# EfficientViT-style multi-scale ReLU linear attention with projection, batch norm and residual

A Trainium2 kernel in raw Bass, and a series of changes to it. Each change is traced through the code, then its result is given.

The kernel runs four phases: weight preparation, the qkv projection, a grouped aggregation convolution, and an output phase that normalises q, projects it, applies batch norm and adds x. Most matrix products use three passes over high and low F32R halves, which are made on ScalarE, VectorE and GpSimd. In the output phase each batch has 8 chunks of 512 pixels, handled as 4 pairs indexed by `J`; sync loads q into a ring of four `qraw` buffers and x into two half-image buffers `xy`. GpSimd adds the projected result into `xy` in place and stores each half from its own DMA queue. Every hand-over is a counted semaphore: `s_x` for loads, `s_out` for stores, `s_n` for normalised tiles, `s_add` for residual additions.

## The inputs

The reference program's inputs, by name, type and shape:

~~~text
x: float32 [16, 256, 64, 64]
L0_conv_w_qkv: float32 [768, 256]
L0_conv_w_dw: float32 [768, 1, 5, 5]
L0_conv_w_pw: float32 [768, 8]
L0_conv_w_proj: float32 [256, 512]
L0_conv_bn_gamma: float32 [256]
L0_conv_bn_beta: float32 [256]
L0_conv_bn_mean: float32 [256]
L0_conv_bn_var: float32 [256]
~~~

## The kernel

This version passes the check below. Parts that the changes do not touch are left out, as marked.

~~~python
from contextlib import ExitStack
import concourse.bass as bass
from concourse import mybir
F32 = mybir.dt.float32
F32R = mybir.dt.float32r
ALU = mybir.AluOpType
ACT = mybir.ActivationFunctionType
AX_X = mybir.AxisListType.X
P = 128
C = 256
H = W = 64
NPIX = H * W
DIM = 8
HEADS = C // DIM
KT = C // P
PATCH = 4
NPL = PATCH * PATCH
NB = H // PATCH
PLANE = NB * NB
GS = NB + 1
GRID = GS * GS
STG = NPL * GRID
TAPS = 5
PADK = 11
KROW = DIM * PADK * PADK
RWIN = KROW - 3 * PADK - 3
BANK = 512
HT = P // DIM
PARTS = 3
EPS = 1e-15
BN_EPS = 1e-5
class Mem:
    def __init__(self, nc, ctx):
        self.nc, self.ctx = nc, ctx
    def sb(self, name, shape, dt=F32):
        return self.ctx.enter_context(self.nc.sbuf_tensor(name, shape, dt))
    def ps(self, name, shape=(P, BANK)):
        return self.ctx.enter_context(self.nc.psum_tensor(name, list(shape), F32))
    def sem(self, name):
        return self.ctx.enter_context(self.nc.semaphore(name))
def split_passes(hi_w, lo_w, hi_x, lo_x):
    return ((hi_w, hi_x), (lo_w, hi_x), (hi_w, lo_x))
def phase0_weights(nc, keep, w_qkv, w_dw, w_pw, w_proj, bn_gamma, bn_beta, bn_mean, bn_var, kern_d):
    G = PARTS * HEADS
    with ExitStack() as ctx:
# ... lines 46 to 68 left out
        def source(job):
            kind, a, b = job
            return wq_nat[:, a, b * P:(b + 1) * P] if kind == "q" else wp_nat[:, b, a * P:(a + 1) * P]
        def target(job, which):
            kind, a, b = job
            if kind == "q":
                return keep[f"wq_{which}"][:, b, a * P:(a + 1) * P]
            return keep[f"wp_{which}"][:, a, b * P:(b + 1) * P]
        with nc.Block() as block:
# ... lines 78 to 90 left out
            def _(act):
# ... lines 92 to 98 left out
                for n, job in enumerate(jobs):
                    act.wait_ge(s_tp, n + 1)
                    nc.scalar.activation(target(job, "hi"), ps[n % 4][:, 0:P], ACT.Copy).then_inc(s_hi, 1)
            @block.vector
            def _(dve):
# ... lines 104 to 162 left out
            def _(pe):
                pe.wait_ge(s_w, 16 * (PARTS * KT + 1))
                pe.wait_ge(s_mask, 5)
                for n, job in enumerate(jobs):
                    if n >= 4:
                        pe.wait_ge(s_lo, n - 3)
                    nc.tensor.transpose(ps[n % 4][:, 0:P], source(job), keep["ident"][:]).then_inc(s_tp, 1)
def phase1_qkv(nc, keep, x_d, grid_d, q_d, n_batch):
    TILES = PARTS * KT
    NBK = NPIX // BANK
    NT = TILES * NBK
    UNITS = STG // (2 * P)
    assert (KT * UNITS) % 4 == 0 and STG - UNITS * 2 * P <= GS
    with ExitStack() as ctx:
# ... lines 177 to 189 left out
        ps_vk = [m.ps(f"ps_vk{i}") for i in range(KT)]
        s_x = m.sem("x_loaded")
        s_zero = m.sem("borders_zeroed")
        s_xh = m.sem("xh_made")
# ... lines 194 to 205 left out
        LOADS = 16 * KT
        def x_view(kt, yo):
            v = xraw[:, kt, :].rearrange("p (by yo bx xo) -> p yo xo by bx", yo=PATCH, by=NB, bx=NB)
            return v[:, yo]
        def x_target(buf, kt, yo):
            return buf[:, kt, yo * PATCH:(yo + 1) * PATCH, :].rearrange("p a (b c) -> p a b c", c=NB)
        def shifted(j, bank):
            yo, xo = bank // 2, 2 * (bank % 2)
            yi, xi = (yo + 2) % PATCH, (xo + 2) % PATCH
            y0, x0 = int(yo >= 2), int(xo >= 2)
            return stage[j][:, yi * PATCH + xi:yi * PATCH + xi + 2, y0:y0 + NB, x0:x0 + NB]
        def planes(ap):
            return ap.rearrange("p (a b c) -> p a b c", b=NB, c=NB)
        def staged_wait(eng, b, n):
            eng.wait_ge(s_ev[n % 2], b * (NT // 2) + n // 2 + 2)
        def unit_tile(j, u, t):
            at = (2 * u + t) * P
            return stage[j][:].rearrange("p a b c -> p (a b c)")[:, at:at + P]
        def slot(half, u):
            return (half * UNITS + u) % 4
        with nc.Block() as block:
            @block.sync
            def _(sp):
                def load_x(b):
                    for kt in range(KT):
                        sp.dma_start(xraw[:, kt, :], x_d[b, kt * P:(kt + 1) * P, :]).then_inc(s_x, 16)
                def stores(b):
                    for t in range(TILES):
# ... lines 234 to 245 left out
                sp.sem_inc(s_qst, 16)
                load_x(0)
                sp.wait_ge(s_zero, PARTS)
                with sp.Fori(0, n_batch - 1) as b:
                    sp.wait_ge(s_xh, b * (KT * PATCH) + KT * PATCH)
                    sp.wait_ge(s_xl, b * (KT * PATCH) + KT * PATCH)
                    load_x(b + 1)
                    stores(b)
                stores(n_batch - 1)
# ... lines 255 to 258 left out
            def _(act):
                def split_hi(b, yo):
                    act.wait_ge(s_x, b * LOADS + LOADS)
                    for kt in range(KT):
                        nc.scalar.activation(x_target(xh, kt, yo), x_view(kt, yo), ACT.Copy).then_inc(s_xh, 1)
                def body(b, last):
                    for t in range(TILES):
# ... lines 266 to 271 left out
                        for bank in range(0, NBK, 2):
                            n = t * NBK + bank
                            act.wait_ge(s_mm, b * NT + n + 1)
                            nc.scalar.activation(shifted(j, bank), planes(ps_qkv[0][:]),
                                                 ACT.Copy).then_inc(s_ev[0], 1)
                            if t == TILES - 1 and not last:
                                yo = bank // 2
                                act.wait_ge(s_mm, b * NT + n + 2)
# ... lines 280 to 282 left out
                def chunk_hi(b, half):
                    for u in range(UNITS):
                        k = (b * KT + half) * UNITS + u
                        act.wait_ge(s_tp, k + 1)
                        act.wait_ge(s_vk, k + 1)
                        nc.scalar.activation(kh[:, slot(half, u)], ps_t[slot(half, u)][:, 0:2 * P].rearrange(
                            "p (a b) -> p a b", a=2), ACT.Relu)
                        nc.scalar.activation(vh[:, slot(half, u), :, 0:P], ps_t[slot(half, u)][:, 2 * P:].rearrange(
                            "p (a b) -> p a b", a=2), ACT.Copy).then_inc(s_th, 1)
                act.sem_inc(s_ev[0], 1)
                for yo in range(PATCH):
# ... lines 294 to 299 left out
                def split_lo(b, yo):
                    pool.wait_ge(s_xh, b * (KT * PATCH) + KT * (yo + 1))
                    for kt in range(KT):
                        nc.gpsimd.tensor_tensor(x_target(xl, kt, yo), x_view(kt, yo),
                                                x_target(xh, kt, yo).bitcast(F32), ALU.subtract).then_inc(s_xl, 1)
# ... lines 305 to 360 left out
            def _(pe):
                def tile_banks(b, t):
                    for bank in range(NBK):
                        n = t * NBK + bank
                        if t == 0 and bank % 2 == 0:
                            yo = bank // 2
                            pe.wait_ge(s_xh, b * (KT * PATCH) + KT * (yo + 1))
# ... lines 368 to 379 left out
                def chunk(b, half):
                    for step in range(UNITS + 2):
# ... lines 382 to 394 left out
                        if step >= 2:
# ... lines 396 to 399 left out
                            for t in range(2):
                                ks, vs = (kh[:, slot(half, u), t], kl[:, slot(half, u), t]), (vh[:, slot(half, u), t], vl[:, slot(half, u), t])
                                for i, (w, mv) in enumerate(split_passes(ks[0], ks[1], vs[0], vs[1])):
                                    last = nc.tensor.matmul(
                                        ps_vk[half][:, 0:P + 2], w, mv, start=(u == 0 and t == 0 and i == 0),
                                        stop=(u == UNITS - 1 and t == 1 and i == 2))
                            last.then_inc(s_vk, 1)
                pe.sem_inc(s_vk, 4)
# ... lines 408 to 413 left out
def kept(nc, ctx, n_batch):
    m = Mem(nc, ctx)
    return {
        "wp_hi": m.sb("wp_hi", [P, 2 * KT, C], F32R), "wp_lo": m.sb("wp_lo", [P, 2 * KT, C], F32R),
        "ident": m.sb("ident", [P, P]), "headmask": m.sb("headmask", [P, HT]),
        "planemask": m.sb("planemask", [P, NPL]), "dimsel": m.sb("dimsel", [P, P]),
        "bn_scale": m.sb("bn_scale", [P, KT]), "bn_bias": m.sb("bn_bias", [P, KT]),
        "eps": m.sb("eps", [P, 1]),
        "vk_a": m.sb("vk_a", [P, n_batch, KT, DIM + 1]),
    }
def phase2_agg(nc, keep, kern_d, grid_d, q_d, n_batch, n_heads):
    NPAIR = n_batch // 2
    SLOTS = PARTS * NPAIR
    UNITS = 2 * NPAIR
    CH = 4
    CHUNKS = PARTS * n_batch // CH
    RING = 3
    PART = (1, 2, 0)
    assert n_batch % CH == 0 and SLOTS % RING == 0 and CHUNKS % RING == 0
    with ExitStack() as ctx:
        m = Mem(nc, ctx)
# ... lines 435 to 439 left out
        bl = [m.sb(f"band_lo{jj}", [P, 4, DIM, PATCH, PATCH], F32R) for jj in range(PARTS)]
        kvf = [m.sb(f"kv_agg{i}", [P, BANK]) for i in range(2)]
        qf = [m.sb(f"q_agg{i}", [P, 2, PLANE]) for i in range(2)]
        kth = m.sb("kt_hi", [P, NPAIR, 4, P], F32R)
# ... lines 444 to 466 left out
        def quadrants(jj):
            w = win[jj][:].rearrange("p (o u w) -> p o u w", o=DIM, u=PADK)
            for a in range(2):
                for b in range(2):
                    us = slice(4 * a + 3, 4 * a - 1 if a else None, -1)
                    ws = slice(4 * b + 3, 4 * b - 1 if b else None, -1)
                    yield 2 * a + b, w[:, :, us, ws]
        with nc.Block() as block:
            @block.sync
            def _(sp):
                def load_grid(h, c):
                    jj, part = c * CH // n_batch, c % (n_batch // CH)
                    sp.wait_ge(s_gl, h * SLOTS + 2 * c + 2)
                    row = (h + PART[jj] * HEADS) * DIM
                    src = grid_d[part * CH:(part + 1) * CH, bass.ds(row, DIM), :]
                    sp.dma_start(xin[c % RING][:].rearrange("p b y x -> p b (y x)"),
                                 src.rearrange("b i (k n) -> (i k) b n", n=GRID)).then_inc(s_in[c % RING], 16)
                def load_window(h, jj):
                    for yi in range(PATCH):
                        for xi in range(PATCH):
                            at = yi * PADK + xi
                            sp.dma_start(win[jj][yi * PATCH + xi:P:NPL, 0:RWIN],
                                         kern_d[h * PARTS + PART[jj], :, at:at + RWIN]).then_inc(s_win[jj], 16)
                def body(h, last):
                    for c in range(CHUNKS):
                        load_grid(h, c)
                        for jj in range(PARTS):
                            if c == min((jj + 1) * CHUNKS // PARTS, CHUNKS - 1) and not last:
                                sp.wait_ge(s_band, h * PARTS + jj + 1)
                                load_window(h + 1, jj)
# ... lines 497 to 502 left out
            def _(pool):
                def band_lo(h, jj):
                    pool.wait_ge(s_bhi, h * PARTS + jj + 1)
                    for n, taps in quadrants(jj):
                        last = nc.gpsimd.tensor_tensor(bl[jj][:, n], taps, bh[jj][:, n].bitcast(F32),
                                                       ALU.subtract)
                    last.then_inc(s_band, 1)
                def grid_lo(h, s):
                    pool.wait_ge(s_gh, h * SLOTS + s + 1)
                    s = s % SLOTS
                    c, half = s // 2, s % 2
                    nc.gpsimd.tensor_tensor(
                        gl[s % RING][:].rearrange("p b y x -> p (b y x)"),
                        xin[c % RING][:, 2 * half:2 * half + 2].rearrange("p b y x -> p (b y x)"),
                        gh[s % RING][:].rearrange("p b y x -> p (b y x)").bitcast(F32),
                        ALU.subtract).then_inc(s_gl, 1)
                def body(h, last):
                    for s in range(SLOTS):
                        if s + 2 < SLOTS or not last:
                            grid_lo(h, s + 2)
                        if s == 1:
                            band_lo(h, 2)
                        for jj in (0, 1):
                            if s == (jj + 1) * NPAIR and not last:
                                band_lo(h + 1, jj)
                pool.sem_inc(s_gl, 2 * RING)
# ... lines 529 to 538 left out
            def _(dve):
                def grid_hi(h, s):
                    dve.wait_ge(s_conv, h * SLOTS + s + 1)
                    wrap, s = s // SLOTS, s % SLOTS
                    c, half = s // 2, s % 2
                    dve.wait_ge(s_in[c % RING], (h + wrap) * (16 * CHUNKS // RING) + 16 * (c // RING + 1))
                    nc.vector.tensor_copy(gh[s % RING][:].rearrange("p b y x -> p (b y x)"),
                                          xin[c % RING][:, 2 * half:2 * half + 2].rearrange("p b y x -> p (b y x)")
                                          ).then_inc(s_gh, 1)
                def band_hi(h, jj):
                    dve.wait_ge(s_win[jj], h * (16 * NPL) + 16 * NPL)
                    for n, taps in quadrants(jj):
                        last = nc.vector.tensor_copy(bh[jj][:, n], taps)
                    last.then_inc(s_bhi, 1)
                def unit_lo(h, u):
                    pair = u % NPAIR
                    dve.wait_ge(s_th, h * UNITS + u + 1)
                    src = ps_t[u % 2][:].rearrange("p (a n) -> p a n", n=P)
                    if u < NPAIR:
                        hi, lo = kth[:, pair], ktl[:, pair]
                    else:
                        hi, lo = vth[:, pair % 2, :, 0:P], vtl[:, pair % 2, :, 0:P]
                    nc.vector.tensor_tensor(lo, src, hi.bitcast(F32), ALU.subtract).then_inc(s_tl, 1)
# ... lines 562 to 576 left out
                def body(h, last):
                    for s in range(SLOTS):
                        if s + 2 < SLOTS or not last:
                            grid_hi(h, s + 2)
                        if s == 1:
                            dve.wait_ge(s_conv, h * SLOTS + 3)
                            band_hi(h, 2)
                        for jj in (0, 1):
                            if s == (jj + 1) * NPAIR and not last:
                                dve.wait_ge(s_conv, h * SLOTS + (jj + 1) * NPAIR + 3)
                                band_hi(h + 1, jj)
# ... lines 588 to 601 left out
            def _(act):
                def read_conv(h, s):
                    jj, pair = s // NPAIR, s % NPAIR
                    act.wait_ge(s_conv, h * SLOTS + s + 4)
                    if jj < 2:
                        act.wait_ge(s_tp, h * UNITS + s + 1)
                        nc.scalar.activation(kvf[s % 2][:], ps_c[s % RING][:],
                                             ACT.Relu if jj == 0 else ACT.Copy).then_inc(s_ev, 1)
                    else:
                        act.wait_ge(s_qst[pair % 2], h * (16 * NPAIR // 2) + 16 * (pair // 2 + 1))
                        nc.scalar.activation(qf[pair % 2][:].rearrange("p b n -> p (b n)"), ps_c[s % RING][:],
                                             ACT.Relu).then_inc(s_ev, 1)
                def store_q(h, pair):
                    act.wait_ge(s_ev, h * SLOTS + 2 * NPAIR + pair + 4)
                    dst = q_d[2 * pair:2 * pair + 2, bass.ds(C + h * DIM, DIM), :]
                    act.dma_start(dst.rearrange("b o (k n) -> (o k) b n", n=PLANE),
                                  qf[pair % 2][:]).then_inc(s_qst[pair % 2], 16)
                def unit_hi(h, u):
# ... lines 620 to 625 left out
                    else:
                        act.wait_ge(s_vk, h * NPAIR + pair - 1 + NPAIR)
                        dst = vth[:, pair % 2, :, 0:P]
                    nc.scalar.activation(dst, src, ACT.Copy).then_inc(s_th, 1)
                def body(h):
                    for s in range(SLOTS):
                        read_conv(h, s)
                        if 1 <= s <= UNITS:
                            unit_hi(h, s - 1)
                        if s > 2 * NPAIR:
                            store_q(h, s - 2 * NPAIR - 1)
                    store_q(h, NPAIR - 1)
# ... lines 638 to 645 left out
            def _(pe):
                def conv(h, s):
# ... lines 648 to 653 left out
                    for a in range(2):
                        for b in range(2):
                            ws = [v[jj][:, 2 * a + b].rearrange("p o y x -> p (o y x)") for v in (bh, bl)]
                            xs = [v[s % RING][:, :, a:a + NB, b:b + NB] for v in (gh, gl)]
                            for w, mv in split_passes(ws[0], ws[1], xs[0], xs[1]):
                                last = nc.tensor.matmul(ps_c[s % RING][:], w, mv, start=(k == 0), stop=(k == 11))
                                k += 1
                    last.then_inc(s_conv, 1)
                def transposes(h, u):
                    pe.wait_ge(s_ev, h * SLOTS + u + 4)
                    pe.wait_ge(s_tl, h * UNITS + u + 1)
                    for t in range(4):
                        last = nc.tensor.transpose(ps_t[u % 2][:, t * P:(t + 1) * P],
                                                   kvf[u % 2][:, t * P:(t + 1) * P], keep["ident"][:])
                    last.then_inc(s_tp, 1)
# ... lines 669 to 677 left out
                                last = nc.tensor.matmul(ps_vk[pair % 2][:, b * (P + 2):(b + 1) * (P + 2)],
                                                        w, mv, start=(k == 0), stop=(k == 5))
                                k += 1
                    last.then_inc(s_vk, 1)
                pe.sem_inc(s_conv, RING)
                pe.sem_inc(s_tp, 2)
                pe.sem_inc(s_vk, NPAIR)
                pe.wait_ge(s_one, 2)
                with pe.Fori(0, n_heads) as h:
                    for s in range(SLOTS):
                        conv(h, s)
                        if 1 <= s <= UNITS:
                            transposes(h, s - 1)
                        if NPAIR + 2 <= s < 2 * NPAIR + 2:
                            vk(h, s - NPAIR - 2)
def phase3_out(nc, keep, x_d, q_d, out_d, n_batch):
    T = 2 * KT
    CHUNKS = NPIX // BANK
    PAIRS = CHUNKS // 2
    NH2 = 2 * HEADS
    RING = 4
    HALF = CHUNKS // 2
    with ExitStack() as ctx:
        m = Mem(nc, ctx)
        qraw = [m.sb(f"q_raw{i}", [P, T, BANK]) for i in range(RING)]
        qh = [m.sb(f"q_hi{i}", [P, T, BANK], F32R) for i in range(2)]
        ql = [m.sb(f"q_lo{i}", [P, T, BANK], F32R) for i in range(2)]
        qn = [m.sb(f"q_norm{i}", [P, BANK]) for i in range(T)]
        nh = [m.sb(f"q_norm_hi{i}", [P, T, BANK], F32R) for i in range(2)]
        nl = [m.sb(f"q_norm_lo{i}", [P, T, BANK], F32R) for i in range(2)]
        xy = [m.sb(f"x_half{i}", [P, KT, NPIX // 2]) for i in range(2)]
        ybn = [m.sb(f"y_bn{i}", [P, BANK]) for i in range(2)]
        mth = [m.sb(f"mt_hi{i}", [P, T, C], F32R) for i in range(2)]
        mtl = [m.sb(f"mt_lo{i}", [P, T, C], F32R) for i in range(2)]
        sdh = m.sb("sden_hi", [P, T, 3 * NH2], F32R)
        sdl = m.sb("sden_lo", [P, T, 3 * NH2], F32R)
        sd = m.sb("sden", [P, T, HT])
        vkd = m.sb("vk_diag", [P, T, P])
        vkh = m.sb("vk_t_hi", [P, T, P], F32R)
        vkl = m.sb("vk_t_lo", [P, T, P], F32R)
        den = m.sb("den", [P, BANK])
        rec = [m.sb(f"rec_hl{i}", [P, BANK], F32R) for i in range(2)]
        spread_f = vkd
        spread = m.sb("spread", [P, T, P], F32R)
        ps_den = m.ps("ps_den")
        ps_r = [m.ps(f"ps_rec{i}") for i in range(2)]
        ps_y = [m.ps(f"ps_y{i}") for i in range(KT)]
        ps_p = [m.ps(f"ps_prep{i}") for i in range(2)]
        s_q = [m.sem(f"q_raw{i}_loaded") for i in range(RING)]
        s_x = [m.sem(f"x_half{i}_loaded") for i in range(2)]
        s_out = [m.sem(f"y_half{i}_stored") for i in range(2)]
        s_c = m.sem("spread_step")
        s_z = m.sem("sden_zeroed")
        s_qh = m.sem("q_hi_made")
        s_ql = m.sem("q_lo_made")
# ... lines 733 to 735 left out
        s_rh = m.sem("rec_hi_made")
        s_rl = m.sem("rec_lo_made")
        s_r = m.sem("rec_spread")
        s_n = m.sem("q_norm_made")
        s_nh = m.sem("q_norm_hi_made")
        s_nl = m.sem("q_norm_lo_made")
        s_y = m.sem("y_made")
        s_bn = m.sem("y_bn_made")
        s_add = m.sem("y_added")
        s_p1 = m.sem("prep_sums_made")
        s_p2 = m.sem("prep_diag_made")
        s_sf = m.sem("prep_sden_made")
        s_sh = m.sem("prep_sden_hi_made")
        s_sl = m.sem("prep_sden_lo_made")
        s_p3 = m.sem("prep_transposed")
        s_p4 = m.sem("prep_vk_hi_made")
        s_p5 = m.sem("prep_vk_lo_made")
        s_p6 = m.sem("prep_mt_made")
        s_p7 = m.sem("prep_mt_hi_made")
        s_p8 = m.sem("prep_mt_lo_made")
        def stored_half(buf, half, kt):
            v = buf[kt * P:(kt + 1) * P, :].rearrange("p (by yo x) -> p by yo x", yo=PATCH, x=W)
            return v[:, :, 2 * half:2 * half + 2, :]
        def chunk_of_half(g, kt, c):
            yo, xo = (c // 2) % 2, 2 * (c % 2)
            v = xy[g][:, kt, :].rearrange("p (by yo bx xo) -> p yo xo by bx", yo=2, by=NB, bx=NB)
            return v[:, yo, xo:xo + 2]
        def heads_mask(n):
            return keep["headmask"][:].rearrange("p (h a) -> p h a", a=1).broadcast_to([P, HT, n])
        def by_batch(eng, body):
            with eng.Fori(0, n_batch // 2 - 1) as i:
                body(i * 2, False, 0)
                body(i * 2 + 1, False, 1)
            body(n_batch - 2, False, 0)
            body(n_batch - 1, True, 1)
        with nc.Block() as block:
            @block.sync
            def _(sp):
                def load_q(b, c):
                    sp.wait_ge(s_n, (b * CHUNKS + c - RING + 1) * T + 2)
                    src = q_d[b, :, c * BANK:(c + 1) * BANK].rearrange("(t p) n -> p t n", p=P)
                    sp.dma_start(qraw[c % RING][:], src).then_inc(s_q[c % RING], 16)
                def load_x(b, half):
                    for kt in range(KT):
                        sp.dma_start(xy[half][:, kt, :].rearrange("p (by yo x) -> p by yo x", by=NB, yo=2),
                                     stored_half(x_d[b], half, kt)).then_inc(s_x[half], 16)
                def body(b, last, par):
                    for J in range(PAIRS):
                        for c in (2 * J + RING, 2 * J + RING + 1):
                            if c < CHUNKS:
                                load_q(b, c)
                            elif not last:
                                load_q(b + 1, c - CHUNKS)
                        if J >= PAIRS // 2 and not last:
                            half = J - PAIRS // 2
                            sp.wait_ge(s_out[half], b * (16 * KT) + 16 * KT)
                            load_x(b + 1, half)
                for c in range(RING):
                    src = q_d[0, :, c * BANK:(c + 1) * BANK].rearrange("(t p) n -> p t n", p=P)
                    sp.dma_start(qraw[c][:], src).then_inc(s_q[c], 16)
                for half in range(2):
                    load_x(0, half)
                by_batch(sp, body)
            def raw_loaded(eng, b, c):
                eng.wait_ge(s_q[c % RING], b * (16 * CHUNKS // RING) + 16 * (c // RING + 1))
            @block.gpsimd
            def _(pool):
                def q_lo(b, c):
                    for t in range(T):
                        pool.wait_ge(s_qh, (b * CHUNKS + c) * T + t + 1)
                        nc.gpsimd.tensor_tensor(ql[c % 2][:, t], qraw[c % RING][:, t],
                                                qh[c % 2][:, t].bitcast(F32), ALU.subtract).then_inc(s_ql, 1)
                def add_x(b, c):
                    for kt in range(KT):
                        half = c // HALF
                        pool.wait_ge(s_x[half], b * (16 * KT) + 16 * KT)
                        pool.wait_ge(s_bn, (b * CHUNKS + c) * KT + kt + 3)
                        v = chunk_of_half(half, kt, c)
                        nc.gpsimd.tensor_tensor(v, ybn[kt][:].rearrange("p (a b c) -> p a b c", a=2, b=NB),
                                                v, ALU.add).then_inc(s_add, 1)
                def store(b, half):
                    pool.wait_ge(s_add, (b * CHUNKS + (half + 1) * HALF) * KT + 2)
                    for kt in range(KT):
                        pool.dma_start(stored_half(out_d[b], half, kt),
                                       xy[half][:, kt, :].rearrange("p (by yo x) -> p by yo x", by=NB, yo=2)
                                       ).then_inc(s_out[half], 16)
                def body(b, last, par):
                    for J in range(PAIRS):
                        for k in range(2):
                            c = 2 * J + RING + k
                            if c < CHUNKS or not last:
                                q_lo(b, c)
                            add_x(b, 2 * J + k)
                        if J % 2:
                            store(b, J // 2)
# ... lines 831 to 839 left out
                    last.then_inc(s_c, 1)
                for c in range(4):
                    q_lo(0, c)
                by_batch(pool, body)
                for h in range(2):
                    pool.wait_ge(s_out[h], 16 * KT * n_batch)
            @block.scalar
            def _(act):
                def q_hi(b, c):
                    act.wait_ge(s_den, b * PAIRS + c // 2 + 1)
                    raw_loaded(act, b, c)
                    for t in range(T):
                        nc.scalar.activation(qh[c % 2][:, t], qraw[c % RING][:, t], ACT.Copy).then_inc(s_qh, 1)
                def den_eps(b, J):
                    act.wait_ge(s_den, b * PAIRS + J + 2)
                    act.wait_ge(s_rl, (b * PAIRS + J) * 2 + 1)
                    nc.scalar.activation(den[:], ps_den[:], ACT.Identity, bias=keep["eps"][:]).then_inc(s_de, 1)
                def rec_hi(b, J):
                    act.wait_ge(s_rc, b * PAIRS + J + 1)
                    act.wait_ge(s_r, (b * PAIRS + J) * (2 * T) + 1)
                    for k in range(2):
                        at = slice(k * NH2, (k + 1) * NH2)
                        nc.scalar.activation(rec[k][at, :], den[at, :], ACT.Copy).then_inc(s_rh, 1)
                def norm_hi(b, c, t):
                    if t == 0:
                        act.wait_ge(s_y, (b * CHUNKS + c) * KT + 2)
                    act.wait_ge(s_n, (b * CHUNKS + c) * T + t + 3)
                    nc.scalar.activation(nh[c % 2][:, t], qn[t][:], ACT.Copy).then_inc(s_nh, 1)
                def bn(b, c, kts):
                    for kt in kts:
                        act.wait_ge(s_y, (b * CHUNKS + c) * KT + kt + 5)
                        act.wait_ge(s_add, (b * CHUNKS + c) * KT + kt + 1)
                        nc.scalar.activation(ybn[kt][:], ps_y[kt][:], ACT.Identity,
                                             bias=keep["bn_bias"][:, kt:kt + 1],
                                             scale=keep["bn_scale"][:, kt:kt + 1]).then_inc(s_bn, 1)
                def vk_hi(b):
                    act.wait_ge(s_p3, b + 1)
                    nc.scalar.activation(vkh[:].rearrange("p t n -> p (t n)"), ps_p[1][:],
                                         ACT.Copy).then_inc(s_p4, 1)
                def mt_hi(b, par, bank):
                    act.wait_ge(s_p6, b * 2 + bank + 1)
                    nc.scalar.activation(mth[par][:, 2 * bank:2 * bank + 2, :].rearrange("p t n -> p (t n)"),
                                         ps_p[bank][:], ACT.Copy).then_inc(s_p7, 1)
                def body(b, last, par):
                    for J in range(PAIRS):
                        for t in range(T):
                            norm_hi(b, 2 * J + 1, t)
                        ahead = J + 1 < PAIRS or not last
                        more = 2 * J + RING < CHUNKS or not last
                        if ahead:
                            den_eps(b, J + 1)
                        if more:
                            q_hi(b, 2 * J + RING)
                        bn(b, 2 * J, (0,))
                        if more:
# ... lines 895 to 899 left out
                            for t in range(T):
                                norm_hi(b, 2 * J + 2, t)
                        bn(b, 2 * J + 1, range(KT))
                        if J == 1 and not last:
                            vk_hi(b + 1)
                        if J == 2 and not last:
                            for bank in range(2):
                                mt_hi(b + 1, 1 - par, bank)
                act.sem_inc(s_bn, 2)
                for k in range(2):
                    q_hi(0, k)
                vk_hi(0)
                for bank in range(2):
                    mt_hi(0, 0, bank)
                den_eps(0, 0)
                rec_hi(0, 0)
                for k in range(2):
                    q_hi(0, 2 + k)
                for t in range(T):
                    norm_hi(0, 0, t)
                by_batch(act, body)
            @block.vector
            def _(dve):
                def norms(b, c):
                    n = (b * CHUNKS + c) * T
                    def product(t):
                        dve.wait_ge(s_r, n + t + 2)
                        nc.vector.tensor_tensor(qn[t][:], qraw[c % RING][:, t], ps_r[t % 2][:],
                                                ALU.mult).then_inc(s_n, 1)
                    def low(t):
                        dve.wait_ge(s_nh, n + t + 1)
                        nc.vector.tensor_tensor(nl[c % 2][:, t], qn[t][:], nh[c % 2][:, t].bitcast(F32),
                                                ALU.subtract).then_inc(s_nl, 1)
                    product(0)
                    for t in range(1, T):
                        product(t)
                        low(t - 1)
                    low(T - 1)
                def invert(b, J):
                    dve.wait_ge(s_de, b * PAIRS + J + 1)
                    nc.vector.reciprocal(den[:], den[:]).then_inc(s_rc, 1)
                    for k in range(2):
                        at, other = slice(k * NH2, (k + 1) * NH2), slice((1 - k) * NH2, (2 - k) * NH2)
                        dve.wait_ge(s_rh, (b * PAIRS + J) * 2 + k + 1)
                        nc.vector.tensor_tensor(rec[k][other, :], den[at, :], rec[k][at, :].bitcast(F32),
                                                ALU.subtract).then_inc(s_rl, 1)
                def prep_diag(b):
                    dve.wait_ge(s_p1, b + 1)
                    sums = ps_p[0][:, 0:KT * HT * (DIM + 1)].rearrange("p (t h e) -> p t h e", t=KT, h=HT)
                    for t in range(T):
                        if t < KT:
                            vk = keep["vk_a"][:, bass.ds(b, 1), t, 0:DIM].broadcast_to([P, HT, DIM])
                        else:
                            vk = sums[:, t - KT, :, 0:DIM]
                        last = nc.vector.tensor_tensor(vkd[:, t].rearrange("p (h e) -> p h e", e=DIM), vk,
                                                       heads_mask(DIM), ALU.mult)
                    last.then_inc(s_p2, 1)
                    for t in range(T):
                        if t < KT:
# ... lines 959 to 976 left out
                def vk_lo(b):
                    dve.wait_ge(s_p4, b + 1)
                    nc.vector.tensor_tensor(vkl[:].rearrange("p t n -> p (t n)"), ps_p[1][:],
                                            vkh[:].rearrange("p t n -> p (t n)").bitcast(F32),
                                            ALU.subtract).then_inc(s_p5, 1)
                def mt_lo(b, par, bank):
                    dve.wait_ge(s_p7, b * 2 + bank + 1)
                    hi, lo = (v[par][:, 2 * bank:2 * bank + 2, :].rearrange("p t n -> p (t n)")
                              for v in (mth, mtl))
                    nc.vector.tensor_tensor(lo, ps_p[bank][:], hi.bitcast(F32), ALU.subtract).then_inc(s_p8, 1)
                def body(b, last, par):
                    for J in range(PAIRS):
                        norms(b, 2 * J + 1)
                        if J + 1 < PAIRS or not last:
                            invert(b, J + 1)
                            if J == PAIRS - 2 and not last:
                                prep_sden(b + 1)
                            norms(b, 2 * J + 2)
                        if not last:
                            if J == 0:
                                prep_diag(b + 1)
# ... lines 998 to 1003 left out
                dve.sem_inc(s_n, 2)
                nc.vector.memset(qn[0][:], 0.0).then_inc(s_z, 1)
                dve.wait_ge(s_z, 1)
                zeros = qn[0][:, 0:3 * NH2].rearrange("p (t n) -> p t n", t=1).broadcast_to([P, T, 3 * NH2])
                for v in (sdh, sdl):
                    nc.vector.tensor_copy(v[:], zeros).then_inc(s_z, 1)
# ... lines 1010 to 1022 left out
            def _(pe):
                def den_tile(b, J, t):
                    pe.wait_ge(s_ql, (b * CHUNKS + 2 * J + 1) * T + t + 1)
                    for k in range(2):
                        cols = slice(NH2, 3 * NH2) if k == 0 else slice(0, 2 * NH2)
                        ws = (sdh[:, t, cols], sdl[:, t, cols])
                        for i, (w, mv) in enumerate(split_passes(ws[0], ws[1], qh[k][:, t], ql[k][:, t])):
                            last = nc.tensor.matmul(ps_den[:], w, mv, start=(t == 0 and k == 0 and i == 0),
                                                    stop=(t == T - 1 and k == 1 and i == 2))
                    if t == T - 1:
                        last.then_inc(s_den, 1)
                def den_start(b, J):
                    if J == 0:
                        pe.wait_ge(s_sl, b + 1)
                def spread_rec(b, c, t):
                    if t == 0:
                        pe.wait_ge(s_rl, b * CHUNKS + c + 2)
                    pe.wait_ge(s_n, (b * CHUNKS + c) * T + t + 1)
                    nc.tensor.matmul(ps_r[t % 2][:], spread[:, t], rec[c % 2][:], start=True,
                                     stop=True).then_inc(s_r, 1)
                def project(b, c, par, between):
                    if c == 0:
                        pe.wait_ge(s_p8, b * 2 + 2)
                    for kt in range(KT):
                        pe.wait_ge(s_bn, (b * CHUNKS + c) * KT + kt + 1)
                        for t in range(T):
                            if kt == 0:
                                pe.wait_ge(s_nl, (b * CHUNKS + c) * T + t + 1)
                            ws = [v[par][:, t, kt * P:(kt + 1) * P] for v in (mth, mtl)]
                            for i, (w, mv) in enumerate(split_passes(ws[0], ws[1], nh[c % 2][:, t],
                                                                     nl[c % 2][:, t])):
                                last = nc.tensor.matmul(ps_y[kt][:], w, mv, start=(t == 0 and i == 0),
                                                        stop=(t == T - 1 and i == 2))
                            if t == T - 1:
                                last.then_inc(s_y, 1)
                            if t % 2:
                                between(kt * 2 + t // 2)
                def prep_sums(b):
                    for t in range(KT):
                        n = HT * (DIM + 1)
                        src = keep["vk_b"][:, bass.ds(b, 1), t * HT:(t + 1) * HT, :]
                        last = nc.tensor.matmul(ps_p[0][:, t * n:(t + 1) * n], keep["dimsel"][:],
                                                src.rearrange("p a h e -> p (a h e)"), start=True, stop=True)
                    last.then_inc(s_p1, 1)
                def prep_transposes(b):
                    pe.wait_ge(s_p2, b + 1)
                    for t in range(T):
                        last = nc.tensor.transpose(ps_p[1][:, t * P:(t + 1) * P], vkd[:, t], keep["ident"][:])
                    last.then_inc(s_p3, 1)
# ... lines 1072 to 1081 left out
                def body(b, last, par):
                    for J in range(PAIRS):
                        ahead = J + 1 < PAIRS or not last
                        if J + 1 < PAIRS:
                            nb, nJ = b, J + 1
                        else:
                            nb, nJ = b + 1, 0
                        if ahead:
                            den_start(nb, nJ)
                            pe.wait_ge(s_de, b * PAIRS + J + 1)
                        for t in range(T):
                            if ahead:
                                den_tile(nb, nJ, t)
                            spread_rec(b, 2 * J + 1, t)
                        project(b, 2 * J, par, lambda n: None)
                        if not last:
                            if J == 0:
                                pe.wait_ge(s_p8, b * 2 + 2)
# ... lines 1100 to 1119 left out
def kernel_body(nc, x, w_qkv, w_dw, w_pw, w_proj, bn_gamma, bn_beta, bn_mean, bn_var, out):
    n_batch = x.shape[0]
    grid_d = nc.dram_tensor("grid", [n_batch, PARTS * C, STG], F32, kind="Internal").ap()
    q_d = nc.dram_tensor("relu_q", [n_batch, 2 * C, NPIX], F32, kind="Internal").ap()
    kern_d = nc.dram_tensor("kernels", [PARTS * HEADS, DIM, KROW], F32, kind="Internal").ap()
    x_d = x.rearrange("b c h w -> b c (h w)")
    out_d = out.rearrange("b c h w -> b c (h w)")
    with ExitStack() as ctx:
        keep = kept(nc, ctx, n_batch)
        with ExitStack() as own:
# ... lines 1130 to 1132 left out
            phase0_weights(nc, keep, w_qkv, w_dw, w_pw, w_proj, bn_gamma, bn_beta, bn_mean, bn_var, kern_d)
            phase1_qkv(nc, keep, x_d, grid_d, q_d, n_batch)
        keep["vk_b"] = Mem(nc, ctx).sb("vk_b", [P, n_batch, HEADS, DIM + 1])
        phase2_agg(nc, keep, kern_d, grid_d, q_d, n_batch, HEADS)
        phase3_out(nc, keep, x_d, q_d, out_d, n_batch)
_INS = ["x", "L0_conv_w_qkv", "L0_conv_w_dw", "L0_conv_w_pw", "L0_conv_w_proj", "L0_conv_bn_gamma",
        "L0_conv_bn_beta", "L0_conv_bn_mean", "L0_conv_bn_var"]
def kernel(**inputs):
# ... lines 1141 to 1146 left out
    for name in _INS:
        a = _np.ascontiguousarray(inputs[name])
        arrays[f"in_{name}"] = a
        args.append(nc.dram_tensor(f"in_{name}", a.shape, _mybir.dt.from_np(a.dtype), kind="ExternalInput").ap())
    args.append(nc.dram_tensor("out_0", inputs["x"].shape, _mybir.dt.float32, kind="ExternalOutput").ap())
    kernel_body(nc, *args)
    r = _run(nc, [arrays], core_ids=[0])
    return r.results[0]["out_0"]
~~~

## The check

Each version is built for the chip and then run in the instruction-level simulator with its race detector on. The run must end, and the outputs must be finite and agree with the reference within bounds. A version can fail by a data race (a PSUM bank conflict among them), a semaphore race, a deadlock, NaN or inf, wrong values, a read of memory that it has not written, or a refusal by the build. The simulator fills memory that was never written with NaN and refuses most reads of bytes that still belong to an earlier tile.

## Change 1, to the kernel above

~~~diff
--- before.py
+++ after.py
@@ -760,6 +760,8 @@
             yo, xo = (c // 2) % 2, 2 * (c % 2)
             v = xy[g][:, kt, :].rearrange("p (by yo bx xo) -> p yo xo by bx", yo=2, by=NB, bx=NB)
             return v[:, yo, xo:xo + 2]
+        def norm_slot(c, t):
+            return (t + c % 2) % 3
         def heads_mask(n):
             return keep["headmask"][:].rearrange("p (h a) -> p h a", a=1).broadcast_to([P, HT, n])
         def by_batch(eng, body):
@@ -776,6 +778,7 @@
                     src = q_d[b, :, c * BANK:(c + 1) * BANK].rearrange("(t p) n -> p t n", p=P)
                     sp.dma_start(qraw[c % RING][:], src).then_inc(s_q[c % RING], 16)
                 def load_x(b, half):
+                    sp.wait_ge(s_out[half], b * (16 * KT))
                     for kt in range(KT):
                         sp.dma_start(xy[half][:, kt, :].rearrange("p (by yo x) -> p by yo x", by=NB, yo=2),
                                      stored_half(x_d[b], half, kt)).then_inc(s_x[half], 16)
@@ -786,15 +789,16 @@
                                 load_q(b, c)
                             elif not last:
                                 load_q(b + 1, c - CHUNKS)
-                        if J >= PAIRS // 2 and not last:
-                            half = J - PAIRS // 2
-                            sp.wait_ge(s_out[half], b * (16 * KT) + 16 * KT)
-                            load_x(b + 1, half)
+                        if J == 0:
+                            load_x(b, 1)
+                        if J == 2 and not last:
+                            load_x(b + 1, 0)
                 for c in range(RING):
                     src = q_d[0, :, c * BANK:(c + 1) * BANK].rearrange("(t p) n -> p t n", p=P)
                     sp.dma_start(qraw[c][:], src).then_inc(s_q[c], 16)
-                for half in range(2):
-                    load_x(0, half)
+                for kt in range(KT):
+                    sp.dma_start(xy[0][:, kt, :].rearrange("p (by yo x) -> p by yo x", by=NB, yo=2),
+                                 stored_half(x_d[0], 0, kt)).then_inc(s_x[0], 16)
                 by_batch(sp, body)
             def raw_loaded(eng, b, c):
                 eng.wait_ge(s_q[c % RING], b * (16 * CHUNKS // RING) + 16 * (c // RING + 1))
~~~

The change defines norm_slot, adds an s_out[half] wait to load_x, loads only xy[0] before the loop, and issues load_x(b, 1) at J == 0 and load_x(b + 1, 0) at J == 2. Two things are to be checked: whether each load_x into xy[half] starts only after the previous store from it has completed, and whether sp's waits on s_out always end, given what store needs from load_q.

`store` issues KT = 2 DMAs of 16 counts, so `s_out[half]` grows by 32 per batch. `load_x(b, 1)` waits for 32·b and `load_x(b + 1, 0)` for 32·(b + 1). No later store can supply these counts, because `add_x` must first see the awaited load in `s_x[half]`. Each load therefore follows the completed store of the batch before, and that store had waited on `s_add` for the in-place additions. The prologue DMAs and `load_x(0, 1)` meet buffers that no store uses yet. Each half is loaded once per batch, as `b * (16 * KT) + 16 * KT` expects.

On pool, `store(b, 0)` ends J == 1, behind `q_lo(b, 6)` and `q_lo(b, 7)`; sp issues those loads at its own J == 1, ahead of the wait at J == 2. `store(b, 1)` ends J == 3, behind `q_lo(b, 10)` and `q_lo(b, 11)`, chunks 2 and 3 of batch b + 1. sp issues them at J == 3, ahead of J == 0 of the next batch. Neither wait stands before a q load its store needs, so both end.

Verdict: it passes the check.

Result: the version passed the check.

## Change 2, on top of change 1

This one passes the check and is taken as given; some later changes start from it.

~~~diff
--- before.py
+++ after.py
@@ -760,8 +760,6 @@
             yo, xo = (c // 2) % 2, 2 * (c % 2)
             v = xy[g][:, kt, :].rearrange("p (by yo bx xo) -> p yo xo by bx", yo=2, by=NB, bx=NB)
             return v[:, yo, xo:xo + 2]
-        def norm_slot(c, t):
-            return (t + c % 2) % 3
         def heads_mask(n):
             return keep["headmask"][:].rearrange("p (h a) -> p h a", a=1).broadcast_to([P, HT, n])
         def by_batch(eng, body):
~~~

## Change 3, on top of change 1

~~~diff
--- before.py
+++ after.py
@@ -702,7 +702,7 @@
         qraw = [m.sb(f"q_raw{i}", [P, T, BANK]) for i in range(RING)]
         qh = [m.sb(f"q_hi{i}", [P, T, BANK], F32R) for i in range(2)]
         ql = [m.sb(f"q_lo{i}", [P, T, BANK], F32R) for i in range(2)]
-        qn = [m.sb(f"q_norm{i}", [P, BANK]) for i in range(T)]
+        qn = [m.sb(f"q_norm{i}", [P, BANK]) for i in range(3)]
         nh = [m.sb(f"q_norm_hi{i}", [P, T, BANK], F32R) for i in range(2)]
         nl = [m.sb(f"q_norm_lo{i}", [P, T, BANK], F32R) for i in range(2)]
         xy = [m.sb(f"x_half{i}", [P, KT, NPIX // 2]) for i in range(2)]
@@ -868,7 +868,7 @@
                     if t == 0:
                         act.wait_ge(s_y, (b * CHUNKS + c) * KT + 2)
                     act.wait_ge(s_n, (b * CHUNKS + c) * T + t + 3)
-                    nc.scalar.activation(nh[c % 2][:, t], qn[t][:], ACT.Copy).then_inc(s_nh, 1)
+                    nc.scalar.activation(nh[c % 2][:, t], qn[norm_slot(c, t)][:], ACT.Copy).then_inc(s_nh, 1)
                 def bn(b, c, kts):
                     for kt in kts:
                         act.wait_ge(s_y, (b * CHUNKS + c) * KT + kt + 5)
@@ -928,11 +928,11 @@
                     n = (b * CHUNKS + c) * T
                     def product(t):
                         dve.wait_ge(s_r, n + t + 2)
-                        nc.vector.tensor_tensor(qn[t][:], qraw[c % RING][:, t], ps_r[t % 2][:],
+                        nc.vector.tensor_tensor(qn[norm_slot(c, t)][:], qraw[c % RING][:, t], ps_r[t % 2][:],
                                                 ALU.mult).then_inc(s_n, 1)
                     def low(t):
                         dve.wait_ge(s_nh, n + t + 1)
-                        nc.vector.tensor_tensor(nl[c % 2][:, t], qn[t][:], nh[c % 2][:, t].bitcast(F32),
+                        nc.vector.tensor_tensor(nl[c % 2][:, t], qn[norm_slot(c, t)][:], nh[c % 2][:, t].bitcast(F32),
                                                 ALU.subtract).then_inc(s_nl, 1)
                     product(0)
                     for t in range(1, T):
~~~

The change reduces qn from T buffers to three and indexes it with norm_slot(c, t) in norm_hi, product and low. Two things are to be checked: whether product overwrites a qn buffer only after norm_hi and low have read its earlier contents, including from one chunk to the next, and whether every use of qn, the zeros in the vector prologue included, stays within three buffers and sees the intended data.

In an even chunk `norm_slot` gives slots 0, 1, 2, 0, so `product(3)` writes the buffer that `low(0)` reads. `norms` issues `product(0)`, `product(1)`, `low(0)`, `product(2)`, `low(1)`, `product(3)`. In chunk 0, `product(3)` waits for `s_r` at 5. That count starts at 1, since `rec_hi(0, 0)` needs 1 before `rec` exists to be spread, so 5 means the `spread_rec` for t = 3. It waits for `s_n` at 4, of which `dve.sem_inc(s_n, 2)` supplies 2: only `product(0)` and `product(1)` are proven. `low(1)` awaits `norm_hi` for t = 1, which also needs `s_n` at 4.

Both proven products precede `low(0)`, so no wait orders its read of `qn[0]` before the write: a data race inside chunk 0. The Trainium skill's "PSUM — Partial Sum Buffer" calls VectorE's queue strict FIFO, and two operations lie between, so a chip may well be unharmed, but the detector still asks for a wait that orders the two.

All slots, and the prologue's `qn[0]`, stay within three buffers.

Verdict: it fails with a data race.

Result: the version failed with a data race.

~~~text
RaceCondition: Single-core race (core 0)
WRITE(q_norm0) without proper synchronization with prior op READ(q_norm0) which is DVE instruction #4661, but this WRITE is only synchronized with DVE instructions through #4660.
Prior Instruction I-7306 : DVE TensorTensor wait:S[q_norm_hi_made]>=1 out=[dt.float32r@q_norm_lo0_set:[[2048, 128], [1, 512]]] in=[dt.float32@q_norm0_set:[[512, 128], [1, 512]], dt.float32@q_norm_hi0_set:[[2048, 128], [1, 512]]] op=AluOpType.subtract  update:S[q_norm_lo_made]++1
Current Instruction I-7312 : DVE TensorTensor wait:S[rec_spread]>=5 out=[dt.float32@q_norm0_set:[[512, 128], [1, 512]]] in=[dt.float32@q_raw0_set+1536:[[2048, 128], [1, 512]], dt.float32@ps_rec1_set:[[512, 128], [1, 512]]] op=AluOpType.mult  update:S[q_norm_made]++1
~~~

## Change 4, on top of change 2

~~~diff
--- before.py
+++ after.py
@@ -776,7 +776,6 @@
                     src = q_d[b, :, c * BANK:(c + 1) * BANK].rearrange("(t p) n -> p t n", p=P)
                     sp.dma_start(qraw[c % RING][:], src).then_inc(s_q[c % RING], 16)
                 def load_x(b, half):
-                    sp.wait_ge(s_out[half], b * (16 * KT))
                     for kt in range(KT):
                         sp.dma_start(xy[half][:, kt, :].rearrange("p (by yo x) -> p by yo x", by=NB, yo=2),
                                      stored_half(x_d[b], half, kt)).then_inc(s_x[half], 16)
~~~

The change removes the s_out[half] wait from load_x, leaving the load positions at J == 0 and J == 2 as they are. Two things are to be checked: whether load_x(b, 1) is ordered after the preceding batch's store has finished reading xy[1], and whether load_x(b + 1, 0) is ordered after add_x and store of batch b have finished with xy[0].

Without the wait, sp's body waits only in `load_q`, on `s_n`. `load_x(b, 1)` follows `load_q(b, 5)`, whose wait of (8·b + 2) · 4 + 2 proves products through chunk 1 of batch b. The end of `store(b - 1, 1)` shows only in `s_out[1]`, which sp no longer reads. For b = 0 there is no earlier store; from b = 1 on this place is unordered too, but it is reached later than the other.

`load_x(1, 0)` is issued at J == 2 of batch 0. pool issues `store(0, 0)` at its J == 1, as DMAs that read `xy[0]`. Before its load, sp has passed `load_q(1, 1)`, which waits for `s_n` at (8 - 2) · 4 + 2 = 26, that is 24 products, chunks 0 to 5. Those counts say nothing of the store's reads. The Trainium skill's "DMA: Bandwidth & Descriptors" gives the completion semaphore as the only order between DMAs, and none is awaited. Batch 1's x can overwrite sums in `xy[0]` that are still being stored: a data race.

Verdict: it fails with a data race.

Result: the version failed with a data race.

~~~text
RaceCondition: Single-core race (core 0)
WRITE(x_half0) without proper synchronization with prior op READ(x_half0) that updates y_half0_stored to 16, but this WRITE only waited on y_half0_stored >= 0. Both are SDMA packets (numbered per (queue, engine) ring, over the whole run, in the order their producers registered them): prior is packets on SWDGE queue 0 (qPoolDynamic) engines 0,1,2,3,4,5,6,7,8,9,10,11,12,13,14,15 (#0 on engine 0); current is packets on HWDGE queue of SP (qSPDynamicHW) engines 0,1,2,3,4,5,6,7,8,9,10,11,12,13,14,15 (#2102 on engine 0): different DMA queues, and nothing but a waited semaphore orders packets across q [cut]
[cut]
~~~

## Change 5, on top of change 2

~~~diff
--- before.py
+++ after.py
@@ -794,9 +794,8 @@
                 for c in range(RING):
                     src = q_d[0, :, c * BANK:(c + 1) * BANK].rearrange("(t p) n -> p t n", p=P)
                     sp.dma_start(qraw[c][:], src).then_inc(s_q[c], 16)
-                for kt in range(KT):
-                    sp.dma_start(xy[0][:, kt, :].rearrange("p (by yo x) -> p by yo x", by=NB, yo=2),
-                                 stored_half(x_d[0], 0, kt)).then_inc(s_x[0], 16)
+                for half in range(2):
+                    load_x(0, half)
                 by_batch(sp, body)
             def raw_loaded(eng, b, c):
                 eng.wait_ge(s_q[c % RING], b * (16 * CHUNKS // RING) + 16 * (c // RING + 1))
~~~

The change replaces the sync prologue's direct DMAs into xy[0] with calls of load_x(0, half) for both halves, while body keeps its own load_x calls. Two things are to be checked: whether the s_x[1] count that add_x awaits for batch b implies that batch's data is in xy[1], and whether every DMA into xy[1] is ordered against add_x and store on that buffer.

The prologue's `load_x(0, 1)` adds 32 to `s_x[1]`, and `body` issues `load_x(0, 1)` again at J == 0 of batch 0, bringing it to 64. `add_x` awaits 32 for batch 0 and 64 for batch 1. Batch 0's own loads thus meet batch 1's threshold before `load_x(1, 1)` has landed. That fault needs batch 1, so the next place is met first.

Both calls of `load_x(0, 1)` wait for `s_out[1]` at 0, which holds at once. Between them sp waits only in `load_q(0, 4)` and `load_q(0, 5)`, for `s_n` at 6 and 10, counts of VectorE products; sp never waits on `s_x`. The second pair of DMAs therefore writes `xy[1]` with the first pair possibly still in flight. Both use sp's queue, yet the Trainium skill's "DMA: Bandwidth & Descriptors" says a later DMA's write may finish before an earlier one's. The two writes race. The bytes are equal, but the two writes are still unordered.

Verdict: it fails with a data race.

Result: the version failed with a data race.

~~~text
RaceCondition: Single-core race (core 0)
WRITE(x_half1) without proper synchronization with prior op WRITE(x_half1) that updates x_half1_loaded to 16, but this WRITE only waited on x_half1_loaded >= 0. Both are SDMA packets (numbered per (queue, engine) ring, over the whole run, in the order their producers registered them): prior is packets on HWDGE queue of SP (qSPDynamicHW) engines 0,1,2,3,4,5,6,7,8,9,10,11,12,13,14,15 (#2094 on engine 0); current is packets on HWDGE queue of SP (qSPDynamicHW) engines 0,1,2,3,4,5,6,7,8,9,10,11,12,13,14,15 (#2098 on engine 0): same ring (engine 0), but no packet from #2094 up to (not including) #20 [cut]
[cut]
~~~
